# A change to a kernel

A Trainium2 kernel in raw Bass. Each change is traced through the code before it is run; then its result is given, and at the end why.

## The inputs

From the reference program:

~~~python
kernel_name = 'mk_conv_attn_hybrid_d2_conv_nchw384_r4_d7ed9b'
~~~

The reference program's inputs, by name, type and shape:

~~~text
x: float32 [16, 96, 16, 16]
L0_conv_w_i2s: float32 [192, 96, 1, 3]
L0_conv_w_s2s: float32 [192, 48, 1, 3]
L0_conv_w_skip: float32 [96, 48, 1, 1]
L0_conv_b_skip: float32 [96]
L1_attn_Wq: float32 [6, 96, 16]
L1_attn_Wk: float32 [6, 96, 16]
L1_attn_Wv: float32 [6, 96, 16]
L1_attn_Wp: float32 [96, 96]
L1_attn_bp: float32 [96]
L1_ffn_gate_w: float32 [96, 4]
L1_ffn_gate_b: float32 [4]
L1_ffn_w1: float32 [4, 96, 384]
L1_ffn_b1: float32 [4, 384]
L1_ffn_w2: float32 [4, 384, 96]
L1_ffn_b2: float32 [4, 96]
~~~

## The kernel

This version passes the check below. Parts that the changes do not touch are left out, as marked.

~~~python
from contextlib import ExitStack
import concourse.bass as bass
from concourse import mybir
F32 = mybir.dt.float32
F32R = mybir.dt.float32r
BF16 = mybir.dt.bfloat16
ALU = mybir.AluOpType
ACT = mybir.ActivationFunctionType
AX = mybir.AxisListType
B, C, ROWS, W = 16, 96, 16, 16
FEAT = 48
PADW = W + 1
HPADW = W + 2
GATE_M = 64 + FEAT
HALF = B // 2
HC = HALF * W
HEADS, HS = 6, 16
VW = 32
VB = 3 * VW + HS
TT = 128
SPB = 4
BT = SPB * TT
NBLK = B * ROWS * W // BT
STEPS = 2 * ROWS
E, HID = 4, 384
NCH = E * HID // 128
CPE = HID // 128
SCALE = float(C) ** -0.5
GATE_STEPS = 14
HG = (3, 2)
UNITS = [(a, t, h) for a in range(2) for t in range(2) for h in range(0, HEADS, HG[t])]
NU = len(UNITS)
TILE_END = [1 + max(u for u, (a, t, _) in enumerate(UNITS) if 2 * a + t == s) for s in range(SPB)]
FILL = [16, 3, 3, 2, 3, 3, 2, 2, 2, 0]
TAIL = SPB * NCH - sum(FILL)
TAIL_EARLY = min(TAIL, 9)
PT_ON_ACT = (1, 2, 4, 6, 8, 9)
VALUES_AT = {2: (0, 1), 5: (2, 3, 4), 7: (5, 6), 9: (7, 8), NU: (9,)}
NPT = 5
EARLY_T0, EARLY_XT = 1, 4
def hybrid_kernel(nc, x, w_input, w_state, b_skip, wq, wk, wv, wp, bp,
                  gate_w, gate_b, w1, b1, w2, b2, ident, ident_bf, causal_bf, lower, out):
    with ExitStack() as ctx:
        def sb(name, shape, dt=F32):
            return ctx.enter_context(nc.sbuf_tensor(name, shape, dt))
        def bank(name):
            return ctx.enter_context(nc.psum_tensor(name, [128, 512], F32))
        def sem(name):
            return ctx.enter_context(nc.semaphore(name))
        id_sb = sb("id_sb", [128, 128])
# ... lines 51 to 61 left out
        LOW, UP = slice(0, FEAT), slice(64, GATE_M)
# ... lines 63 to 105 left out
        nmax = sb("nmax", [128, 3, HG[0]])
        den = sb("den", [128, 3, HG[0]])
        rden = sb("rden", [128, 3, HG[0]])
        p_sb = sb("p_sb", [128, 3, 512])
        pt_sb = sb("pt_sb", [128, NPT, 512])
        o_t = sb("o_t", [C, TT])
        t1 = sb("t1", [128, SPB, C])
# ... lines 113 to 138 left out
        M = bank("M")
        A = bank("A")
        S = [bank("S0"), bank("S1")]
        T = bank("T")
        F = [bank("F0"), bank("F1"), bank("F2")]
        G = F + [A]
        L1 = [F[0], A, F[1], F[2]]
        L2 = [F[0], F[2], F[1], F[2]]
        K = [M, T]
        def last_chunk(bank):
            return max(c for c in range(NCH) if L1[c % 4] is bank)
        gates_ready = sem("gates_ready")
        skip_ready = sem("skip_ready")
# ... lines 152 to 156 left out
        scores_ready = sem("scores_ready")
        pt_ready = sem("pt_ready")
        av_ready = sem("av_ready")
        proj_ready = sem("proj_ready")
        x2t_ready = sem("x2t_ready")
        route_t_ready = sem("route_t_ready")
        hid_ready = sem("hid_ready")
# ... lines 164 to 171 left out
        exp_done = sem("exp_done")
        ot_done = sem("ot_done")
# ... lines 174 to 186 left out
        rden_done = sem("rden_done")
        pt_done = sem("pt_done")
# ... lines 189 to 192 left out
        x2lo_done = sem("x2lo_done")
        route_dve = sem("route_dve")
        comb = sem("comb")
        scaled = sem("scaled")
# ... lines 197 to 215 left out
        W_REC, W_QK, W_ALL = 2, 3, 8
        N_WIN = 14
        N_ZEROED = 7
        N_WREC = 6
        block = ctx.enter_context(nc.Block())
        def x_row(r0):
            return x_pad[:, bass.ds(r0 * (B * PADW), B * PADW)].rearrange("p (b w) -> p b w", w=PADW)
        KBD = 6 * 16
        TRI = 3 * HS
        def out_parts(slot):
            return [divmod(i, NCH) for i in range(sum(FILL[:slot]), sum(FILL[:slot + 1]))]
        def wait_alone(eng, semaphore, value):
            if not isinstance(value, int):
                value = eng.snap(eng.to_reg(value))
            eng.wait_ge(zeroed, N_ZEROED)
            eng.wait_ge(semaphore, value)
        def skip_out(row, hb):
            return t_cm[:].rearrange("p (b t) -> p b t", t=ROWS * W)[:, hb * HALF:(hb + 1) * HALF, bass.ds(row * W, W)]
        SWAPS = ((0, slice(FEAT, GATE_M), 0), (1, slice(0, 64), 1))
        CROSS = ((0, slice(0, FEAT), 1, slice(64, GATE_M)), (1, slice(64, GATE_M), 0, slice(0, FEAT)))
        def as_f32(ap):
            return ap.bitcast(F32)
        def queries_taken(eng, n, g):
            if isinstance(n, int) and n == 0:
                eng.wait_ge(q_in_first[g], 32)
            else:
                eng.wait_ge(q_in[g], 32 * n)
        def keys_taken(eng, n, a, g):
            if (a, g) != (0, 1):
                eng.wait_ge(kbd_in[a][g], KBD * (n + 1))
            elif isinstance(n, int) and n == 0:
                eng.wait_ge(kbd_in_first, KBD)
            else:
                eng.wait_ge(kbd_in[a][g], KBD * n)
        def load_queries(eng, g, taken, parts=(0, 1)):
            for part in parts:
                eng.dma_start(as_f32(q_st[part * TRI:(part + 1) * TRI, g, :]),
                              as_f32(q_cur[g * TRI:(g + 1) * TRI, part, :])).then_inc(taken[g], 16)
        def load_keys(eng, a, g, n=None):
# ... lines 255 to 258 left out
            for below in ((True, False) if n is not None else (False, True)):
                if n is not None and not below:
                    wait_alone(eng, klo_done, n + 1)
                for i in range(3):
# ... lines 263 to 265 left out
                    else:
                        dst, src = k_bd[i * HS:(i + 1) * HS, a, :, g, i, :], k_cur[rows_h, :, cols]
                    eng.dma_start(as_f32(dst), as_f32(src)).then_inc(taken, 16)
        @block.sync
        def _(sp):
            row = B * PADW
            gates_st = wst_sb[:, 0:4 * GATE_M].rearrange("p (k m) -> p k m", m=GATE_M)
            gates_in = w_state[:, 0:4 * GATE_M].rearrange("p (k m) -> p k m", m=GATE_M)
            for blk, cols, blk_from in SWAPS:
                sp.dma_start(win_sb[:, blk::2, cols], w_input[:, blk_from::2, cols]).then_inc(w_input_in, 16)
            for i, (r0, r1) in enumerate(((0, 2), (2, 4), (4, 10), (10, ROWS))):
                sp.dma_start(x_pad[:, r0 * row:r1 * row], x[:, r0 * row:r1 * row]).then_inc(x_in[i], 16)
                if i == 0:
                    for blk, cols, blk_from in SWAPS:
                        sp.dma_start(gates_st[:, blk::2, cols], gates_in[:, blk_from::2, cols]).then_inc(w_rec_in, 16)
                if i == 1:
                    sp.dma_start(bsk_sb[:], b_skip).then_inc(w_rec_in, 16)
                if i == 3:
                    for dst, src in ((id_sb[:], ident), (idb_sb[:], ident_bf), (causal_sb[:], causal_bf),
                                     (lower_sb[:], lower), (wraw[:, 0:C], wq), (wraw[:, C:2 * C], wk),
                                     (wraw[:, 2 * C:], gate_w), (wv_sb[:], wv), (wp_sb[:], wp), (bp_sb[:], bp),
                                     (gb_sb[:], gate_b), (b1_sb[:], b1), (b2_sb[:], b2), (w2_sb[:], w2)):
                        sp.dma_start(dst, src).then_inc(w_in, 16)
                    sp.dma_start(w1raw, w1).then_inc(w1_in, 16)
            def stage(n):
                sp.dma_start(t_st[:], t_cm[:, bass.ds(n * BT, BT)]).then_inc(t_staged, 16)
            def store_y(n):
                wait_alone(sp, comb, 16 * n + 16)
                sp.dma_start(out[bass.ds(n, 1)].rearrange("a p s c -> p (a s) c"), y_sb[:]).then_inc(y_out, 16)
            def body(n, first=False, store=True, more=True):
                if first:
                    load_keys(sp, 0, 0, n)
                else:
                    wait_alone(sp, scores_ready, NU * n)
                    wait_alone(sp, qlo_done, n + 1)
                    load_queries(sp, 0, q_in)
                    load_queries(sp, 1, q_in)
                    wait_alone(sp, klo_done, n + 1)
                    load_keys(sp, 0, 0)
                    load_keys(sp, 0, 1)
                if store:
                    store_y(n - 2)
                load_keys(sp, 1, 0)
                load_keys(sp, 1, 1)
                if more:
                    wait_alone(sp, tt_ready, n + 2)
                    stage(n + 2)
            sp.wait_ge(zeroed, N_ZEROED)
            sp.wait_ge(t_half, STEPS)
            stage(1)
            body(0, first=True, store=False)
            body(1, store=False)
            with sp.Fori(2, NBLK - 2) as n:
                body(n)
            for n in range(NBLK - 2, NBLK):
                body(n, more=False)
            store_y(NBLK - 2)
            for s0, s1 in ((0, SPB - 1), (SPB - 1, SPB)):
                sp.wait_ge(comb, 16 * (NBLK - 1) + 4 * s1)
                sp.dma_start(out[NBLK - 1, :, s0:s1], y_sb[:, s0:s1]).then_inc(y_out, 16)
            sp.wait_ge(y_out, 16 * (NBLK + 1))
        @block.gpsimd
        def _(pool):
            nc.gpsimd.memset(h_pad[:], 0.0).then_inc(zeroed, 1)
            nc.gpsimd.memset(cell[:], 0.0).then_inc(zeroed, 1)
            nc.gpsimd.memset(as_f32(k_bd[:]), 0.0).then_inc(zeroed, 1)
            nc.gpsimd.memset(v_cur[:], 0.0).then_inc(zeroed, 1)
            nc.gpsimd.memset(nhalf[:], -0.5).then_inc(zeroed, 1)
            nc.gpsimd.memset(as_f32(ones2[:]), 0.0).then_inc(zeroed, 1)
            nc.gpsimd.memset(as_f32(b2hl[:]), 0.0).then_inc(zeroed, 1)
            pool.wait_ge(zeroed, N_ZEROED)
            def rstd1(n):
                wait_alone(pool, ln1_aggr, 4 * n + 4)
                nc.gpsimd.tensor_scalar(ve1[:], mv1[:, :, 1], 1e-5, None, ALU.add).then_inc(rs1_step, 1)
                pool.wait_ge(rs1_step, 2 * n + 1)
                nc.gpsimd.tensor_tensor(rs1[:], ve1[:], nhalf[:], ALU.pow).then_inc(rs1_step, 1)
            def rstd2(n, s):
                wait_alone(pool, ln2_aggr, 4 * n + s + 1)
                nc.gpsimd.tensor_scalar(ve2[:, s:s + 1], mv2[:, s, 1:2], 1e-5, None, ALU.add).then_inc(rs2_step, 1)
                pool.wait_ge(rs2_step, 8 * n + 2 * s + 1)
                nc.gpsimd.tensor_tensor(rs2[:, s:s + 1], ve2[:, s:s + 1], nhalf[:, 0:1], ALU.pow).then_inc(rs2_step, 1)
            def residual(n):
                pool.wait_ge(t0_done, n + 1)
                nc.gpsimd.tensor_tensor(tb[:], t0[:], bp_sb[:].unsqueeze(1).to_broadcast((128, SPB, C)),
                                        ALU.add).then_inc(tb_done, 1)
            def scale(n, u):
                wait_alone(pool, rden_done, NU * n + u + 1)
                _, t, _ = UNITS[u]
                nk = TT * (t + 1)
                for i in range(HG[t]):
                    p = p_sb[:, u % 3, i * nk:(i + 1) * nk]
                    last = nc.gpsimd.tensor_scalar(p, p, rden[:, u % 3, i:i + 1], 1.0, ALU.mult, ALU.mult)
                last.then_inc(scaled, 1)
            def x1_whole(n):
                wait_alone(pool, x1lo_done, n + 1)
                nc.gpsimd.tensor_tensor(x1f[:], as_f32(x1hi[:]), as_f32(x1lo[:]), ALU.add).then_inc(x1f_done, 1)
            def keep_t1(n, first):
                wait_alone(pool, t1_done, 4 * n + 4)
                if not first:
                    wait_alone(pool, comb, 16 * n)
                nc.gpsimd.tensor_copy(t1p[:], t1[:]).then_inc(t1p_done, 1)
            def body(n, first=False, last=False):
                scale(n, 0)
                for j in range(NU):
                    if j + 1 < NU:
                        scale(n, j + 1)
                    if j == EARLY_T0 + 1 and not last:
                        rstd1(n + 1)
                    for s in range(SPB - 1):
                        if j == TILE_END[s] + 1:
                            rstd2(n, s)
                rstd2(n, SPB - 1)
                keep_t1(n, first)
                if not last:
                    residual(n + 1)
                    x1_whole(n + 1)
            pool.wait_ge(w_in, 16 * N_WIN)
            rstd1(0)
            x1_whole(0)
# ... lines 385 to 390 left out
        def take_pt(eng, n, u, first=False):
            t = UNITS[u][1]
            w = HG[t] * (t + 1) * TT
            eng.wait_ge(pt_ready, NU * n + u + 1)
            if u >= NPT or not first:
                eng.wait_ge(av_ready, NU * n + u - NPT + 1)
            copy = nc.scalar.copy if u in PT_ON_ACT else nc.vector.tensor_copy
            copy(pt_sb[:, u % NPT, 0:w], T[:, 0:w]).then_inc(pt_done, 1)
        @block.scalar
        def _(act):
            gates_st = wst_sb[:, 0:4 * GATE_M].rearrange("p (k m) -> p k m", m=GATE_M)
# ... lines 402 to 407 left out
            def cell_gates(m, hb, src):
                act.wait_ge(gates_ready, m + 1)
                nc.scalar.activation(gate[:, hb], src[0:GATE_M, 0:2 * HC].rearrange("p (c n) -> p c n", c=2), ACT.Sigmoid
                                     ).then_inc(gates_done, 1)
            def cell_out(m, hb):
                act.wait_ge(cell_dve, 3 * m + 3)
                nc.scalar.activation(tc_sb[UP, hb], cell[UP, hb], ACT.Tanh).then_inc(cell_tanh, 1)
# ... lines 415 to 421 left out
            act.wait_ge(w_in, 16 * N_WIN)
            nc.scalar.copy(whi[:], wraw[:]).then_inc(w_act, 1)
            def take_t0(n, first=False):
                act.wait_ge(tt_ready, n + 1)
                if not first:
                    act.wait_ge(tb_done, n)
                nc.scalar.copy(t0[:], M[:, 0:SPB * C].rearrange("p (s c) -> p s c", s=SPB)).then_inc(t0_done, 1)
            def take_x1(n):
                act.wait_ge(xt_ready, n + 1)
                nc.scalar.copy(x1hi[:], M[0:C, :]).then_inc(x1hi_done, 1)
            def take_q(n):
                act.wait_ge(q_ready, n + 1)
                nc.scalar.mul(q_cur[:, 0, :], S[0][0:C, :], SCALE).then_inc(qhi_done, 1)
            def take_k(n):
                act.wait_ge(k_ready, n + 1)
                nc.scalar.copy(k_cur[:, 0, :], S[1][0:C, :]).then_inc(khi_done, 1)
            def take_v(n):
                act.wait_ge(v_ready, n + 1)
                nc.scalar.copy(v_cur[:, :, :, 0:3 * VW].rearrange("p s b (u w) -> p s b u w", w=VW)[..., 0:HS],
                               M[:, 0:SPB * C].rearrange("p (s b u d) -> p s b u d", s=SPB, b=2, u=3)
                               ).then_inc(v_done, 1)
            def exps(n, u, first=False):
                act.wait_ge(max_done, NU * n + u + 1)
                if u >= 3 or not first:
                    act.wait_ge(pt_ready, NU * n + u - 2)
                _, t, _ = UNITS[u]
                nk = TT * (t + 1)
                for i in range(HG[t]):
                    last = nc.scalar.activation(p_sb[:, u % 3, i * nk:(i + 1) * nk], S[u % 2][:, i * nk:(i + 1) * nk],
                                                ACT.Exp, bias=nmax[:, u % 3, i:i + 1],
                                                accum_out=den[:, u % 3, i:i + 1])
                last.then_inc(exp_done, 1)
            def heads_out(n, s, first=False):
                act.wait_ge(av_ready, NU * n + TILE_END[s])
                if s or not first:
                    act.wait_ge(proj_ready, 4 * n + s)
                nc.scalar.copy(o_t[:], A[0:C, 0:TT]).then_inc(ot_done, 1)
            def body(n, first=False, last=False):
                if not first:
                    act.wait_ge(route_dve, GATE_STEPS * (n - 1) + 3)
                    nc.scalar.activation(ge[:], gd[:], ACT.Exp).then_inc(route_exp, 1)
                exps(n, 0, first)
                take_v(n)
                exps(n, 1, first)
                for j in range(NU):
                    for s in range(SPB - 1):
                        if j == TILE_END[s]:
                            heads_out(n, s, first)
                    if j in PT_ON_ACT:
                        take_pt(act, n, j, first)
                    if j + 2 < NU:
                        exps(n, j + 2, first)
                    if j == EARLY_T0 and not last:
                        take_t0(n + 1)
                    if j == EARLY_XT and not last:
                        take_x1(n + 1)
                heads_out(n, SPB - 1, first)
                if not last:
                    for a in range(2):
                        for g in range(2):
                            keys_taken(act, n, a, g)
                    for g in range(2):
                        queries_taken(act, n, g)
                    take_q(n + 1)
                    take_k(n + 1)
                act.wait_ge(x2t_ready, n + 1)
                nc.scalar.copy(x2hi[:], T[0:C, :]).then_inc(x2hi_done, 1)
                if not first:
                    act.wait_ge(y_ready, 4 * n)
                for c in range(NCH):
                    act.wait_ge(hid_ready, NCH * n + c + 1)
                    nc.scalar.activation(hid[:, c, :], L1[c % 4][:], ACT.Gelu, bias=b1_sb[:, c:c + 1]
                                         ).then_inc(gelu_done, 1)
# ... lines 495 to 502 left out
            for g in range(2):
                load_queries(act, g, q_in_first, parts=(1,))
            nc.scalar.copy(b2t[:], b2_sb[:]).then_inc(w_act, 1)
            act.wait_ge(w1_in, 16)
            nc.scalar.copy(w1hi[:], w1raw).then_inc(w_act, 1)
            body(0, first=True)
            with act.Fori(1, NBLK - 1) as n:
# ... lines 510 to 514 left out
        def _(dve):
            V = nc.vector
            steps = [0]
            def setup_step(ins):
                steps[0] += 1
                ins.then_inc(w_dve, 1)
# ... lines 521 to 525 left out
            def split_qk_weights():
                dve.wait_ge(w_act, 1)
                setup_step(V.tensor_tensor(wlo[:], wraw[:], as_f32(whi[:]), ALU.subtract))
# ... lines 529 to 539 left out
            def new_cell(m, hb):
                dve.wait_ge(gates_done, m + 1)
                V.tensor_tensor(ig[UP, hb], gate[LOW, hb, 0], gate[LOW, hb, 1], ALU.mult).then_inc(cell_dve, 1)
                V.tensor_tensor(fc[UP, hb], gate[UP, hb, 0], cell[UP, hb], ALU.mult).then_inc(cell_dve, 1)
                dve.wait_ge(cell_dve, 3 * m + 2)
                V.tensor_tensor(cell[UP, hb], fc[UP, hb], ig[UP, hb], ALU.add).then_inc(cell_dve, 1)
# ... lines 546 to 554 left out
            def add_skip(m, hb, row):
                dve.wait_ge(skip_ready, m + 1)
                V.scalar_tensor_tensor(skip_out(row, hb), K[hb][0:C, 0:HC].rearrange("p (b w) -> p b w", w=W),
                                       bsk_sb[:, 0:1], x_row(row)[:, hb * HALF:(hb + 1) * HALF, 1:], ALU.add, ALU.add
                                       ).then_inc(t_half, 1)
# ... lines 560 to 584 left out
            def normalize1(n):
                dve.wait_ge(rs1_step, 2 * n + 2)
                for s in range(SPB):
                    V.tensor_scalar(xh[:, s], t0[:, s], mv1[:, s, 0:1], rs1[:, s:s + 1],
                                    ALU.subtract, ALU.mult).then_inc(xh_done, 1)
            def x1_rest(n):
                dve.wait_ge(x1hi_done, n + 1)
                V.tensor_tensor(x1lo[:], M[0:C, :], as_f32(x1hi[:]), ALU.subtract).then_inc(x1lo_done, 1)
            def q_rest(n):
                dve.wait_ge(qhi_done, n + 1)
                V.scalar_tensor_tensor(q_cur[:, 1, :], S[0][0:C, :], SCALE, as_f32(q_cur[:, 0, :]), ALU.mult, ALU.subtract
                                       ).then_inc(qlo_done, 1)
            def k_rest(n):
                dve.wait_ge(khi_done, n + 1)
                V.tensor_tensor(k_cur[:, 1, :], S[1][0:C, :], as_f32(k_cur[:, 0, :]), ALU.subtract
                                ).then_inc(klo_done, 1)
            def row_max(n, u):
                _, t, _ = UNITS[u]
                nk = TT * (t + 1)
                dve.wait_ge(scores_ready, NU * n + u + 1)
                V.tensor_reduce(nmax[:, u % 3, 0:HG[t]], S[u % 2][:, 0:HG[t] * nk].rearrange("p (h k) -> p h k", k=nk),
                                AX.X, ALU.max, negate=True).then_inc(max_done, 1)
            def recip(n, u):
                dve.wait_ge(exp_done, NU * n + u + 1)
                hg = HG[UNITS[u][1]]
                V.reciprocal(rden[:, u % 3, 0:hg], den[:, u % 3, 0:hg]).then_inc(rden_done, 1)
            def attn_residual(n, s, first=False):
                dve.wait_ge(proj_ready, 4 * n + s + 1)
                dve.wait_ge(tb_done, n + 1)
                if s == 0 and not first:
                    dve.wait_ge(t1p_done, n)
                V.tensor_tensor(t1[:, s], M[:, 0:C], tb[:, s], ALU.add).then_inc(t1_done, 1)
                dve.wait_ge(t1_done, 4 * n + s + 1)
                V.bn_stats(st2[:, s], t1[:, s]).then_inc(ln2_stats, 1)
                wait_alone(dve, ln2_stats, 4 * n + s + 1)
                V.bn_aggr(mv2[:, s], st2[:, s]).then_inc(ln2_aggr, 1)
            def normalize2(n, s):
                dve.wait_ge(rs2_step, 8 * n + 2 * s + 2)
                V.tensor_scalar(xh2[:, s], t1[:, s], mv2[:, s, 0:1], rs2[:, s:s + 1],
                                ALU.subtract, ALU.mult).then_inc(xh2_done, 1)
            def route(n, part):
                base = GATE_STEPS * n
                ej = (128, SPB, E, E)
                of_j = ge[:].unsqueeze(2).to_broadcast(ej)
                of_e = ge[:].unsqueeze(3).to_broadcast(ej)
                if part == 0:
                    dve.wait_ge(route_t_ready, n + 1)
                    V.tensor_tensor(gl[:].rearrange("p s e -> p (s e)"), M[:, 0:SPB * E], gb_sb[:], ALU.add
                                    ).then_inc(route_dve, 1)
                    dve.wait_ge(route_dve, base + 1)
                    V.tensor_reduce(gm[:], gl[:], AX.X, ALU.max).then_inc(route_dve, 1)
                    dve.wait_ge(route_dve, base + 2)
                    V.tensor_tensor(gd[:], gl[:], gm[:].unsqueeze(2).to_broadcast((128, SPB, E)), ALU.subtract
                                    ).then_inc(route_dve, 1)
                    return
                if part == 2:
                    dve.wait_ge(route_dve, base + 9)
                    V.tensor_reduce(gs2[:], gkp[:], AX.X, ALU.add).then_inc(route_dve, 1)
                    V.tensor_reduce(gs[:], ge[:], AX.X, ALU.add).then_inc(route_dve, 1)
                    dve.wait_ge(route_dve, base + 11)
                    V.scalar_tensor_tensor(gdn[:], gs[:], 1e-9, gs2[:], ALU.mult, ALU.add).then_inc(route_dve, 1)
                    dve.wait_ge(route_dve, base + 12)
                    V.reciprocal(grd[:], gdn[:]).then_inc(route_dve, 1)
                    dve.wait_ge(route_dve, base + 13)
                    V.tensor_tensor(gw[:], gkp[:], grd[:].unsqueeze(2).to_broadcast((128, SPB, E)), ALU.mult
                                    ).then_inc(route_dve, 1)
                    dve.wait_ge(route_dve, base + 14)
                    return
                dve.wait_ge(route_exp, n + 1)
                V.tensor_tensor(gtr[:], of_j, of_e, ALU.is_gt).then_inc(route_dve, 1)
                V.tensor_tensor(geq[:], of_j, of_e, ALU.is_equal).then_inc(route_dve, 1)
                dve.wait_ge(route_dve, base + 5)
                V.tensor_tensor(geo[:].rearrange("p s e j -> p s (e j)"), geq[:].rearrange("p s e j -> p s (e j)"),
                                lower_sb[:].unsqueeze(1).to_broadcast((128, SPB, E * E)), ALU.mult).then_inc(route_dve, 1)
                dve.wait_ge(route_dve, base + 6)
                V.tensor_tensor(gbt[:], gtr[:], geo[:], ALU.add).then_inc(route_dve, 1)
                dve.wait_ge(route_dve, base + 7)
                V.tensor_reduce(grk[:], gbt[:], AX.X, ALU.add).then_inc(route_dve, 1)
                dve.wait_ge(route_dve, base + 8)
                V.scalar_tensor_tensor(gkp[:], grk[:], 1.5, ge[:], ALU.is_lt, ALU.mult).then_inc(route_dve, 1)
            def combine(n, s, first):
                dve.wait_ge(y_ready, 4 * n + s + 1)
                dve.wait_ge(t1p_done, n + 1)
                if s == 0 and not first:
                    dve.wait_ge(y_out, 16 * n)
                for e in range(E):
                    if e:
                        dve.wait_ge(comb, 16 * n + 4 * s + e)
                    V.scalar_tensor_tensor(y_sb[:, s], L2[s][:, e * C:(e + 1) * C], gw[:, s, e:e + 1],
                                           t1p[:, s] if e == 0 else y_sb[:, s], ALU.mult, ALU.add).then_inc(comb, 1)
            def body(n, first=False, second=False, last=False):
                if not first:
                    route(n - 1, 1)
                recip(n, 0)
                if first:
                    row_max(0, 1)
                else:
                    route(n - 1, 2)
                for j in range(NU):
                    if j + 2 < NU:
                        row_max(n, j + 2)
                    if j + 1 < NU:
                        recip(n, j + 1)
                    if j not in PT_ON_ACT:
                        take_pt(dve, n, j, first)
                    if j == EARLY_XT + 1 and not last:
                        x1_rest(n + 1)
                    if not first and j:
                        for s, c in out_parts(j - 1):
                            if c == NCH - 1:
                                combine(n - 1, s, second)
                    if not last:
                        if j == EARLY_T0 + 1:
                            norm1(n + 1)
                        if j == EARLY_T0 + 2:
                            normalize1(n + 1)
                    for s in range(SPB - 1):
                        if j == TILE_END[s] + 1:
                            attn_residual(n, s, first)
                        if j == TILE_END[s] + 2:
                            normalize2(n, s)
                attn_residual(n, SPB - 1)
                if not last:
                    q_rest(n + 1)
                normalize2(n, SPB - 1)
                if not last:
                    k_rest(n + 1)
                dve.wait_ge(x2hi_done, n + 1)
                V.tensor_tensor(x2lo[:], T[0:C, :], as_f32(x2hi[:]), ALU.subtract).then_inc(x2lo_done, 1)
                if not first:
                    for s in range(sum(FILL[:-1]) // NCH, SPB):
                        combine(n - 1, s, second)
                route(n, 0)
                if not last:
                    row_max(n + 1, 0)
                    row_max(n + 1, 1)
# ... lines 721 to 737 left out
        def _(pe):
            mm = nc.tensor.matmul
            def split3(dst, hi_l, lo_l, hi_r, lo_r, stop=True, **kw):
                mm(dst, hi_l, hi_r, start=True, stop=False, **kw)
                mm(dst, hi_l, lo_r, start=False, stop=False, **kw)
                return mm(dst, lo_l, hi_r, start=False, stop=stop, **kw)
# ... lines 744 to 762 left out
            def skip(m, hb, fresh=False):
                bs = slice(hb * HALF, (hb + 1) * HALF)
                if not fresh:
                    pe.wait_ge(t_half, m - 1)
                mm(K[hb][0:C, 0:HC], wsk_sb[:], h_pad[:, bs, 1:1 + W], start=True, stop=True).then_inc(skip_ready, 1)
            def half_step(m, q, row, fresh=False, more=True):
                state_part(m, q)
                skip(m - 2, q % 2, fresh)
                if more:
                    input_part(m + 2, (q + 2) % 4, row + 1)
# ... lines 773 to 788 left out
            def keep_clock(count):
                for _ in range(count):
                    mm(F[0][:, 0:HG[0] * TT], idb_sb[:], causal_sb[:], start=True, stop=True)
# ... lines 792 to 805 left out
            def channels_first(n):
                for s in range(SPB):
                    pe.wait_ge(xh_done, 4 * n + s + 1)
                    last = nc.tensor.transpose(M[0:C, s * TT:(s + 1) * TT], xh[:, s], id_sb[:])
                last.then_inc(xt_ready, 1)
            def project_q(n):
                pe.wait_ge(x1lo_done, n + 1)
                split3(S[0][0:C, :], whi[:, 0:C], wlo[:, 0:C], x1hi[:], x1lo[:]).then_inc(q_ready, 1)
            def project_k(n):
                split3(S[1][0:C, :], whi[:, C:2 * C], wlo[:, C:2 * C], x1hi[:], x1lo[:]).then_inc(k_ready, 1)
            def project_v(n):
                pe.wait_ge(x1f_done, n + 1)
                for s in range(SPB):
                    last = mm(M[:, s * C:(s + 1) * C], x1f[:, s * TT:(s + 1) * TT], wv_sb[:], start=True, stop=True)
                last.then_inc(v_ready, 1)
            def scores(n, u):
                a, t, h0 = UNITS[u]
                nh, nk, s = HG[t], TT * (t + 1), 2 * a + t
                if u >= 2:
                    pe.wait_ge(exp_done, NU * n + u - 1)
                elif u == 0:
                    pe.wait_ge(qlo_done, n + 1)
                    pe.wait_ge(klo_done, n + 1)
                if u < 2:
                    queries_taken(pe, n, u)
                if t == 0:
                    keys_taken(pe, n, a, h0 // 3)
                dst = S[u % 2][:, 0:nh * nk].rearrange("p (h k) -> p h k", k=nk)
                ts = slice(s * TT, (s + 1) * TT)
                for g in range(h0 // 3, (h0 + nh - 1) // 3 + 1):
                    i0, i1 = max(h0 - 3 * g, 0), min(h0 + nh - 3 * g, 3)
                    d = dst[:, 3 * g + i0 - h0:3 * g + i1 - h0]
                    mm(d, q_st[:, g, ts], k_bd[:, a, 0, g, i0:i1, 0:nk], start=(3 * g + i0 == h0), stop=False,
                       skip_group_check=True)
                    mm(d, q_st[:, g, ts], k_bd[:, a, 1, g, i0:i1, 0:nk], start=False, stop=False,
                       skip_group_check=True)
                mm(dst[:, :, nk - TT:nk], idb_sb[:], causal_sb[:, 0:nh, :], start=False, stop=True, skip_group_check=True
                   ).then_inc(scores_ready, 1)
            def probs_t(n, u, first=False):
                pe.wait_ge(scaled, NU * n + u + 1)
                if u:
                    pe.wait_ge(pt_done, NU * n + u)
                elif not first:
                    pe.wait_ge(x2lo_done, n)
                t = UNITS[u][1]
                for i in range(HG[t] * (t + 1)):
                    last = nc.tensor.transpose(T[:, i * TT:(i + 1) * TT], p_sb[:, u % 3, i * TT:(i + 1) * TT], id_sb[:])
                last.then_inc(pt_ready, 1)
            def values(n, u, first=False):
                a, t, h0 = UNITS[u]
                s = 2 * a + t
                pe.wait_ge(pt_done, NU * n + u + 1)
                if u == 0:
                    pe.wait_ge(v_done, n + 1)
                if h0 == 0:
                    if s or not first:
                        pe.wait_ge(ot_done, 4 * n + s)
                    if s == 0 and not first:
                        pe.wait_ge(gelu_done, NCH * (n - 1) + last_chunk(A) + 1)
                for kt in range(t + 1):
                    for i in range(HG[t]):
                        h = h0 + i
                        c0 = (i * (t + 1) + kt) * TT
                        v = v_cur[:, 2 * a + kt].rearrange("p b w -> p (b w)")[:, h * VW:(h + 1) * VW]
                        last = mm(A[VW * (h % 3):VW * (h % 3) + VW, 0:TT], v, pt_sb[:, u % NPT, c0:c0 + TT],
                                  start=(kt == 0 and h < 3), stop=(kt == t and h >= 3), skip_group_check=True)
                last.then_inc(av_ready, 1)
            def project_out(n, s):
                pe.wait_ge(ot_done, 4 * n + s + 1)
                mm(M[:, 0:C], o_t[:], wp_sb[:], start=True, stop=True).then_inc(proj_ready, 1)
            def expert_out(n, parts):
                for s, c in parts:
                    dst = L2[s]
                    if c == 0:
                        if s == 3:
                            pe.wait_ge(comb, 16 * n + 8)
                        else:
                            pe.wait_ge(gelu_done, NCH * n + last_chunk(dst) + 1)
                        mm(dst[:, 0:E * C], ones2[:], b2hl[:], start=True, stop=False, skip_group_check=True)
                    if s == 0:
                        pe.wait_ge(gelu_done, NCH * n + c + 1)
                    e = c // CPE
                    last = mm(dst[:, e * C:(e + 1) * C], hid[:, c, s * TT:(s + 1) * TT], w2_sb[:, c],
                              start=False, stop=(c == NCH - 1), skip_group_check=True)
                    if c == NCH - 1:
                        last.then_inc(y_ready, 1)
            def expert_hidden(n, chunks, first):
                for c in chunks:
                    if c >= 4:
                        pe.wait_ge(gelu_done, NCH * n + c - 3)
                    elif c == 1:
                        pe.wait_ge(ot_done, 4 * n + 4)
                    elif not first:
                        pe.wait_ge(comb, 16 * n - 16 + 4 * (c + 1))
                    cs = slice(c * 128, (c + 1) * 128)
                    dst = L1[c % 4][:]
                    mm(dst, w1hi[:, cs], x2hi[:], start=True, stop=False)
                    mm(dst, w1lo[:, cs], x2hi[:], start=False, stop=False)
                    if c == 0:
                        pe.wait_ge(x2lo_done, n + 1)
                    mm(dst, w1hi[:, cs], x2lo[:], start=False, stop=True).then_inc(hid_ready, 1)
            def route_logits(n):
                for s in range(SPB):
                    ts = slice(s * TT, (s + 1) * TT)
                    last = split3(M[:, s * E:(s + 1) * E], x2hi[:, ts], x2lo[:, ts], whi[:, 2 * C:2 * C + E],
                                  wlo[:, 2 * C:2 * C + E], skip_group_check=True)
                last.then_inc(route_t_ready, 1)
            def body(n, first=False, last=False):
                tail = [divmod(i, NCH) for i in range(SPB * NCH - TAIL, SPB * NCH)]
                for j in range(NU):
# ... lines 916 to 919 left out
                            expert_out(n - 1, out_parts(j))
                        for u in VALUES_AT.get(j, ()):
                            values(n, u, first)
                    else:
                        start = [] if first else out_parts(0)
                        expert_out(n - 1, start[:NCH])
                        scores(n, 2)
# ... lines 927 to 948 left out
                if not last:
                    pe.wait_ge(exp_done, NU * n + NU)
                    project_q(n + 1)
                for u in VALUES_AT[NU]:
                    values(n, u, first)
                if not last:
                    project_k(n + 1)
                pe.wait_ge(t1_done, 4 * n + 3)
                project_out(n, SPB - 1)
                if not first:
                    expert_out(n - 1, tail[0:TAIL_EARLY])
                if first:
                    keep_clock(16)
                pe.wait_ge(xh2_done, 4 * n + 4)
                pe.wait_ge(pt_done, NU * n + NU)
                for s in range(SPB):
                    ins = nc.tensor.transpose(T[0:C, s * TT:(s + 1) * TT], xh2[:, s], id_sb[:])
                ins.then_inc(x2t_ready, 1)
                if not first:
                    expert_out(n - 1, tail[TAIL_EARLY:])
                if first:
                    pe.wait_ge(w_dve, W_ALL)
                pe.wait_ge(x2hi_done, n + 1)
                expert_hidden(n, range(0, 3), first)
                pe.wait_ge(t1_done, 4 * n + 4)
                route_logits(n)
# ... lines 975 to 994 left out
            for dst, cols, ready in ((S[1], slice(C, 2 * C), k_ready), (S[0], slice(0, C), q_ready)):
                mm(dst[0:C, :], whi[:, cols], x1lo[:], start=False, stop=True).then_inc(ready, 1)
            project_v(0)
            keep_clock(16)
# ... lines 999 to 1007 left out
def kernel(x, L0_conv_w_i2s, L0_conv_w_s2s, L0_conv_w_skip, L0_conv_b_skip, L1_attn_Wq, L1_attn_Wk, L1_attn_Wv,
# ... lines 1009 to 1015 left out
    GROUP = 3
# ... lines 1017 to 1050 left out
    a["gate_b"] = np.broadcast_to(np.tile(np.asarray(L1_ffn_gate_b), SPB), (128, SPB * E))
# ... lines 1052 to 1064 left out
    for name, v in a.items():
        v = np.ascontiguousarray(v)
        arrays[f"in_{name}"] = v
        args[name] = nc.dram_tensor(f"in_{name}", v.shape, mybir.dt.from_np(v.dtype), kind="ExternalInput").ap()
    args["out"] = nc.dram_tensor("out_y", (NBLK, 128, SPB, C), F32, kind="ExternalOutput").ap()
# ... lines 1070 to 1074 left out
~~~

## The check

Each version is built for the chip and then run in the instruction-level simulator with its race detector on. The run must end, and the outputs must be finite and agree with the reference within bounds. A version can fail by a data race, a semaphore race, a deadlock, NaN or inf, wrong values, a read of memory that it has not written, or a refusal by the build. The simulator fills memory that was never written with NaN and refuses most reads of bytes that still belong to an earlier tile.

## Change 1, to the kernel above

~~~diff
--- before.py
+++ after.py
@@ -35,6 +35,7 @@
 TAIL = SPB * NCH - sum(FILL)
 TAIL_EARLY = min(TAIL, 9)
 PT_ON_ACT = (1, 2, 4, 6, 8, 9)
+PT_ON_ACT_FIRST = (1, 4, 7, 9)
 VALUES_AT = {2: (0, 1), 5: (2, 3, 4), 7: (5, 6), 9: (7, 8), NU: (9,)}
 NPT = 5
 EARLY_T0, EARLY_XT = 1, 4
@@ -106,6 +107,10 @@
         nmax = sb("nmax", [128, 3, HG[0]])
         den = sb("den", [128, 3, HG[0]])
         rden = sb("rden", [128, 3, HG[0]])
+        den_f = sb("den_f", [128, 2, HEADS])
+        rden_f = sb("rden_f", [128, 2, HEADS])
+        rden_c = sb("rden_c", [128, HEADS, HS])
+        rden_t = sb("rden_t", [C, TT])
         p_sb = sb("p_sb", [128, 3, 512])
         pt_sb = sb("pt_sb", [128, NPT, 512])
         o_t = sb("o_t", [C, TT])
@@ -145,6 +150,9 @@
         L1 = [F[0], A, F[1], F[2]]
         L2 = [F[0], F[2], F[1], F[2]]
         K = [M, T]
+        S_FIRST = S + [F[0]]
+        T_FIRST = [T, F[1]]
+        R = F[2]
         def last_chunk(bank):
             return max(c for c in range(NCH) if L1[c % 4] is bank)
         gates_ready = sem("gates_ready")
@@ -157,6 +165,11 @@
         scores_ready = sem("scores_ready")
         pt_ready = sem("pt_ready")
         av_ready = sem("av_ready")
+        spread_ready = sem("spread_ready")
+        spread_done = sem("spread_done")
+        rden_spread = sem("rden_spread")
+        rden_f_done = sem("rden_f_done")
+        pt_f_done = [sem("pt_f_done0"), sem("pt_f_done1")]
         proj_ready = sem("proj_ready")
         x2t_ready = sem("x2t_ready")
         route_t_ready = sem("route_t_ready")
@@ -235,6 +248,16 @@
         CROSS = ((0, slice(0, FEAT), 1, slice(64, GATE_M)), (1, slice(64, GATE_M), 0, slice(0, FEAT)))
         def as_f32(ap):
             return ap.bitcast(F32)
+        def row_of(h):
+            return 2 * (h % 3) + h // 3
+        def is_first(n):
+            return isinstance(n, int) and n == 0
+        def pt_on_act(n, u):
+            return u in (PT_ON_ACT_FIRST if is_first(n) else PT_ON_ACT)
+        def s_bank(n, u):
+            return S_FIRST[u % 3] if is_first(n) else S[u % 2]
+        def t_bank(n, u):
+            return T_FIRST[u % 2] if is_first(n) else T
         def queries_taken(eng, n, g):
             if isinstance(n, int) and n == 0:
                 eng.wait_ge(q_in_first[g], 32)
@@ -349,7 +372,7 @@
                 nc.gpsimd.tensor_tensor(tb[:], t0[:], bp_sb[:].unsqueeze(1).to_broadcast((128, SPB, C)),
                                         ALU.add).then_inc(tb_done, 1)
             def scale(n, u):
-                wait_alone(pool, rden_done, NU * n + u + 1)
+                wait_alone(pool, rden_done, NU * n + u + 1 - NU)
                 _, t, _ = UNITS[u]
                 nk = TT * (t + 1)
                 for i in range(HG[t]):
@@ -359,15 +382,26 @@
             def x1_whole(n):
                 wait_alone(pool, x1lo_done, n + 1)
                 nc.gpsimd.tensor_tensor(x1f[:], as_f32(x1hi[:]), as_f32(x1lo[:]), ALU.add).then_inc(x1f_done, 1)
+            def spread(s):
+                pool.wait_ge(rden_f_done, s + 1)
+                if s:
+                    pool.wait_ge(spread_ready, s)
+                nc.gpsimd.tensor_copy(rden_c[:], rden_f[:, s % 2].unsqueeze(2).to_broadcast((128, HEADS, HS))
+                                      ).then_inc(rden_spread, 1)
             def keep_t1(n, first):
                 wait_alone(pool, t1_done, 4 * n + 4)
                 if not first:
                     wait_alone(pool, comb, 16 * n)
                 nc.gpsimd.tensor_copy(t1p[:], t1[:]).then_inc(t1p_done, 1)
             def body(n, first=False, last=False):
-                scale(n, 0)
+                if not first:
+                    scale(n, 0)
                 for j in range(NU):
-                    if j + 1 < NU:
+                    if first:
+                        for s in range(SPB):
+                            if j + 1 == TILE_END[s]:
+                                spread(s)
+                    elif j + 1 < NU:
                         scale(n, j + 1)
                     if j == EARLY_T0 + 1 and not last:
                         rstd1(n + 1)
@@ -394,8 +428,9 @@
             eng.wait_ge(pt_ready, NU * n + u + 1)
             if u >= NPT or not first:
                 eng.wait_ge(av_ready, NU * n + u - NPT + 1)
-            copy = nc.scalar.copy if u in PT_ON_ACT else nc.vector.tensor_copy
-            copy(pt_sb[:, u % NPT, 0:w], T[:, 0:w]).then_inc(pt_done, 1)
+            copy = nc.scalar.copy if pt_on_act(n, u) else nc.vector.tensor_copy
+            done = pt_f_done[u % 2] if is_first(n) else pt_done
+            copy(pt_sb[:, u % NPT, 0:w], t_bank(n, u)[:, 0:w]).then_inc(done, 1)
         @block.scalar
         def _(act):
             gates_st = wst_sb[:, 0:4 * GATE_M].rearrange("p (k m) -> p k m", m=GATE_M)
@@ -444,18 +479,27 @@
                 act.wait_ge(max_done, NU * n + u + 1)
                 if u >= 3 or not first:
                     act.wait_ge(pt_ready, NU * n + u - 2)
-                _, t, _ = UNITS[u]
+                a, t, h0 = UNITS[u]
+                s = 2 * a + t
                 nk = TT * (t + 1)
+                if first and h0 == 0 and s > 1:
+                    act.wait_ge(rden_f_done, s - 1)
                 for i in range(HG[t]):
-                    last = nc.scalar.activation(p_sb[:, u % 3, i * nk:(i + 1) * nk], S[u % 2][:, i * nk:(i + 1) * nk],
-                                                ACT.Exp, bias=nmax[:, u % 3, i:i + 1],
-                                                accum_out=den[:, u % 3, i:i + 1])
+                    row = row_of(h0 + i)
+                    total = den_f[:, s % 2, row:row + 1] if first else den[:, u % 3, i:i + 1]
+                    last = nc.scalar.activation(p_sb[:, u % 3, i * nk:(i + 1) * nk],
+                                                s_bank(n, u)[:, i * nk:(i + 1) * nk],
+                                                ACT.Exp, bias=nmax[:, u % 3, i:i + 1], accum_out=total)
                 last.then_inc(exp_done, 1)
-            def heads_out(n, s, first=False):
+            def heads_out(n, s):
                 act.wait_ge(av_ready, NU * n + TILE_END[s])
-                if s or not first:
-                    act.wait_ge(proj_ready, 4 * n + s)
+                act.wait_ge(proj_ready, 4 * n + s)
                 nc.scalar.copy(o_t[:], A[0:C, 0:TT]).then_inc(ot_done, 1)
+            def take_spread(s):
+                act.wait_ge(spread_ready, s + 1)
+                if s:
+                    act.wait_ge(ot_done, s)
+                nc.scalar.copy(rden_t[:], R[0:C, 0:TT]).then_inc(spread_done, 1)
             def body(n, first=False, last=False):
                 if not first:
                     act.wait_ge(route_dve, GATE_STEPS * (n - 1) + 3)
@@ -465,17 +509,23 @@
                 exps(n, 1, first)
                 for j in range(NU):
                     for s in range(SPB - 1):
-                        if j == TILE_END[s]:
-                            heads_out(n, s, first)
-                    if j in PT_ON_ACT:
+                        if j == TILE_END[s] and not first:
+                            heads_out(n, s)
+                    if pt_on_act(n, j):
                         take_pt(act, n, j, first)
                     if j + 2 < NU:
                         exps(n, j + 2, first)
+                    for s in range(SPB - 1):
+                        if j == TILE_END[s] and first:
+                            take_spread(s)
                     if j == EARLY_T0 and not last:
                         take_t0(n + 1)
                     if j == EARLY_XT and not last:
                         take_x1(n + 1)
-                heads_out(n, SPB - 1, first)
+                if first:
+                    take_spread(SPB - 1)
+                else:
+                    heads_out(n, SPB - 1)
                 if not last:
                     for a in range(2):
                         for g in range(2):
@@ -602,12 +652,21 @@
                 _, t, _ = UNITS[u]
                 nk = TT * (t + 1)
                 dve.wait_ge(scores_ready, NU * n + u + 1)
-                V.tensor_reduce(nmax[:, u % 3, 0:HG[t]], S[u % 2][:, 0:HG[t] * nk].rearrange("p (h k) -> p h k", k=nk),
+                V.tensor_reduce(nmax[:, u % 3, 0:HG[t]], s_bank(n, u)[:, 0:HG[t] * nk].rearrange("p (h k) -> p h k", k=nk),
                                 AX.X, ALU.max, negate=True).then_inc(max_done, 1)
             def recip(n, u):
                 dve.wait_ge(exp_done, NU * n + u + 1)
                 hg = HG[UNITS[u][1]]
                 V.reciprocal(rden[:, u % 3, 0:hg], den[:, u % 3, 0:hg]).then_inc(rden_done, 1)
+            def recip_tile(s):
+                dve.wait_ge(exp_done, TILE_END[s])
+                V.reciprocal(rden_f[:, s % 2], den_f[:, s % 2]).then_inc(rden_f_done, 1)
+            def heads_scaled(s):
+                dve.wait_ge(av_ready, TILE_END[s])
+                if s:
+                    dve.wait_ge(proj_ready, s)
+                dve.wait_ge(spread_done, s + 1)
+                V.tensor_tensor(o_t[:], A[0:C, 0:TT], rden_t[:], ALU.mult).then_inc(ot_done, 1)
             def attn_residual(n, s, first=False):
                 dve.wait_ge(proj_ready, 4 * n + s + 1)
                 dve.wait_ge(tb_done, n + 1)
@@ -675,18 +734,24 @@
             def body(n, first=False, second=False, last=False):
                 if not first:
                     route(n - 1, 1)
-                recip(n, 0)
                 if first:
                     row_max(0, 1)
                 else:
+                    recip(n, 0)
                     route(n - 1, 2)
                 for j in range(NU):
                     if j + 2 < NU:
                         row_max(n, j + 2)
-                    if j + 1 < NU:
+                    if j + 1 < NU and not first:
                         recip(n, j + 1)
-                    if j not in PT_ON_ACT:
+                    if not pt_on_act(n, j):
                         take_pt(dve, n, j, first)
+                    if first:
+                        for s in range(SPB):
+                            if j + 1 == TILE_END[s]:
+                                recip_tile(s)
+                            if j == TILE_END[s]:
+                                heads_scaled(s)
                     if j == EARLY_XT + 1 and not last:
                         x1_rest(n + 1)
                     if not first and j:
@@ -703,6 +768,8 @@
                             attn_residual(n, s, first)
                         if j == TILE_END[s] + 2:
                             normalize2(n, s)
+                if first:
+                    heads_scaled(SPB - 1)
                 attn_residual(n, SPB - 1)
                 if not last:
                     q_rest(n + 1)
@@ -821,8 +888,10 @@
             def scores(n, u):
                 a, t, h0 = UNITS[u]
                 nh, nk, s = HG[t], TT * (t + 1), 2 * a + t
-                if u >= 2:
+                if u >= 2 and not is_first(n):
                     pe.wait_ge(exp_done, NU * n + u - 1)
+                elif u >= 3:
+                    pe.wait_ge(exp_done, u - 2)
                 elif u == 0:
                     pe.wait_ge(qlo_done, n + 1)
                     pe.wait_ge(klo_done, n + 1)
@@ -830,7 +899,7 @@
                     queries_taken(pe, n, u)
                 if t == 0:
                     keys_taken(pe, n, a, h0 // 3)
-                dst = S[u % 2][:, 0:nh * nk].rearrange("p (h k) -> p h k", k=nk)
+                dst = s_bank(n, u)[:, 0:nh * nk].rearrange("p (h k) -> p h k", k=nk)
                 ts = slice(s * TT, (s + 1) * TT)
                 for g in range(h0 // 3, (h0 + nh - 1) // 3 + 1):
                     i0, i1 = max(h0 - 3 * g, 0), min(h0 + nh - 3 * g, 3)
@@ -842,19 +911,27 @@
                 mm(dst[:, :, nk - TT:nk], idb_sb[:], causal_sb[:, 0:nh, :], start=False, stop=True, skip_group_check=True
                    ).then_inc(scores_ready, 1)
             def probs_t(n, u, first=False):
-                pe.wait_ge(scaled, NU * n + u + 1)
-                if u:
-                    pe.wait_ge(pt_done, NU * n + u)
-                elif not first:
-                    pe.wait_ge(x2lo_done, n)
+                if first:
+                    pe.wait_ge(exp_done, u + 1)
+                    if u >= 2:
+                        pe.wait_ge(pt_f_done[u % 2], u // 2)
+                else:
+                    pe.wait_ge(scaled, NU * n + u + 1 - NU)
+                    if u:
+                        pe.wait_ge(pt_done, NU * n + u - NU)
+                    else:
+                        pe.wait_ge(x2lo_done, n)
                 t = UNITS[u][1]
                 for i in range(HG[t] * (t + 1)):
-                    last = nc.tensor.transpose(T[:, i * TT:(i + 1) * TT], p_sb[:, u % 3, i * TT:(i + 1) * TT], id_sb[:])
+                    last = nc.tensor.transpose(t_bank(n, u)[:, i * TT:(i + 1) * TT], p_sb[:, u % 3, i * TT:(i + 1) * TT], id_sb[:])
                 last.then_inc(pt_ready, 1)
             def values(n, u, first=False):
                 a, t, h0 = UNITS[u]
                 s = 2 * a + t
-                pe.wait_ge(pt_done, NU * n + u + 1)
+                if first:
+                    pe.wait_ge(pt_f_done[u % 2], u // 2 + 1)
+                else:
+                    pe.wait_ge(pt_done, NU * n + u + 1 - NU)
                 if u == 0:
                     pe.wait_ge(v_done, n + 1)
                 if h0 == 0:
@@ -870,6 +947,12 @@
                         last = mm(A[VW * (h % 3):VW * (h % 3) + VW, 0:TT], v, pt_sb[:, u % NPT, c0:c0 + TT],
                                   start=(kt == 0 and h < 3), stop=(kt == t and h >= 3), skip_group_check=True)
                 last.then_inc(av_ready, 1)
+            def turn_sums(s):
+                pe.wait_ge(rden_spread, s + 1)
+                if s:
+                    pe.wait_ge(spread_done, s)
+                nc.tensor.transpose(R[0:C, 0:TT], rden_c[:].rearrange("p r d -> p (r d)"), id_sb[:]
+                                    ).then_inc(spread_ready, 1)
             def project_out(n, s):
                 pe.wait_ge(ot_done, 4 * n + s + 1)
                 mm(M[:, 0:C], o_t[:], wp_sb[:], start=True, stop=True).then_inc(proj_ready, 1)
@@ -920,6 +1003,9 @@
                             expert_out(n - 1, out_parts(j))
                         for u in VALUES_AT.get(j, ()):
                             values(n, u, first)
+                        for s in range(SPB - 1):
+                            if first and j == TILE_END[s]:
+                                turn_sums(s)
                     else:
                         start = [] if first else out_parts(0)
                         expert_out(n - 1, start[:NCH])
@@ -951,6 +1037,8 @@
                     project_q(n + 1)
                 for u in VALUES_AT[NU]:
                     values(n, u, first)
+                if first:
+                    turn_sums(SPB - 1)
                 if not last:
                     project_k(n + 1)
                 pe.wait_ge(t1_done, 4 * n + 3)
@@ -958,9 +1046,14 @@
                 if not first:
                     expert_out(n - 1, tail[0:TAIL_EARLY])
                 if first:
+                    pe.wait_ge(exp_done, NU)
                     keep_clock(16)
                 pe.wait_ge(xh2_done, 4 * n + 4)
-                pe.wait_ge(pt_done, NU * n + NU)
+                if first:
+                    for done in pt_f_done:
+                        pe.wait_ge(done, NU // 2)
+                else:
+                    pe.wait_ge(pt_done, NU * n)
                 for s in range(SPB):
                     ins = nc.tensor.transpose(T[0:C, s * TT:(s + 1) * TT], xh2[:, s], id_sb[:])
                 ins.then_inc(x2t_ready, 1)
@@ -968,6 +1061,7 @@
                     expert_out(n - 1, tail[TAIL_EARLY:])
                 if first:
                     pe.wait_ge(w_dve, W_ALL)
+                    pe.wait_ge(spread_done, SPB)
                 pe.wait_ge(x2hi_done, n + 1)
                 expert_hidden(n, range(0, 3), first)
                 pe.wait_ge(t1_done, 4 * n + 4)
~~~

### Trace

1. Hunks in order.
- New `PT_ON_ACT_FIRST`.
- SBUF `den_f`, `rden_f` [128,2,6], `rden_c` [128,6,16], `rden_t` [96,128]: 48+48+384+512 = 992 bytes per partition.
- Banks: `S_FIRST` = S0,S1,F0; `T_FIRST` = T,F1; `R` = F2. Six new semaphores; helpers keyed on `is_first(n)`.
- Pool: `scale` wait lowered by NU; `spread` added; block 0 skips `scale`.
- `take_pt`: bank and semaphore by block.
- ACT: `exps` sums into `den_f`; `heads_out` skipped in block 0; `take_spread` added.
- DVE: `recip_tile`, `heads_scaled` (A × `rden_t` into `o_t`); block 0 skips `recip`.
- PE: waits in `scores`, `probs_t`, `values`; `turn_sums`; waits before `keep_clock`, x2 transposes and `expert_hidden`.

2. Constants. HG=(3,2) gives units 0..9 with (a,t,h0): 0=(0,0,0), 1=(0,0,3), 2..4=(0,1,0/2/4), 5,6=(1,0,·), 7..9=(1,1,·). NU=10, TILE_END=[2,5,7,10].

3. Is the scaling mathematically aligned? `values` puts head h at A partitions 32*(h%3). The v slice `h*VW` in a row with VB=112: h=0 takes columns 0..31, values in 0..15. h=3 takes 96..127, where 96..111 are zeros and 112..127 are b=1,u=0. h=4 takes 128..159 with values at 144..159. So head h sits at 32*(h%3)+16*(h//3), which is 16*`row_of(h)`. Rows for h=0..5 are 0,2,4,1,3,5, all written in each tile. `rden_c` flattened is [128 queries, 96]; its transpose is [96,128], matching `A[0:C, 0:TT]`. Dividing after the value product is linear, so the values match.

4. Scores over three banks. Unit 3 reuses S0; `wait_ge(exp_done, u - 2)` = 1 means exp of unit 0 is finished. Unit 9 waits 7, exp of unit 6. Unit 2 in F0 has no wait; earlier `keep_clock` writes to F0 are on PE, where matmuls complete in order per the Trainium skill (TensorE page). Does `nmax[u%3]` survive? `row_max(u)` follows scores u, which waited for exp u-3, the last reader. At the seam, scores (1,0) follow `project_q(1)`, behind `exp_done` 10. Closed.

5. p_sb: exps(u) for u≥3 waits pt_ready u-2, transposition of u-3. Could exps(1,0) overwrite slot 0 (unit 9) with only pt_ready 8? `max_done` 11 needs scores (1,0). PE issues those after the unit 9 transposes, since block 0 body ends before them. Closed through PE order.

6. Transposed banks. Even units use T, odd use F1. `probs_t(2)` waits pt_f_done0≥1 (unit 0); `probs_t(9)` waits pt_f_done1≥4 (units 1,3,5,7). Can increments from two engines satisfy a wait wrongly? pt_f_done0 has units 0,2,6,8 on DVE and 4 on ACT. Copy u needs pt_ready u+1, which needed the previous same-parity copy, so each semaphore is serial. `values(9)` waits 5. Before `T` is reused, both are ≥5. A single pt_done would not have had this chain; the split provides it.

7. pt_sb: copy 5 waits av_ready 1, copy 9 waits 5; slot u%5 is free. In block 1, copy 0 waits av_ready 6. Good.

8. Denominator slots. exps of unit 5 (tile 2) waits rden_f_done 1, unit 7 waits 2; the `den_f` slot was read. `recip_tile(s)` waits exp_done TILE_END[s]: 2,5,7,10. Does `recip_tile(2)` overwrite `rden_f[:,0]` under `spread(0)`? DVE ran `heads_scaled(0)` at j=2, waiting spread_done 1, which follows spread_ready 1 and rden_spread 1. `heads_scaled(1)` at j=5 covers `recip_tile(3)` at j=9. Closed.

9. `rden_c`: `spread(s)` waits spread_ready s. R: `turn_sums(s)` waits spread_done s. `rden_t`: `take_spread(s)` waits ot_done s. `o_t`: DVE waits proj_ready s. A: the next tile's `values` waits ot_done s. All adjacent reuses are fenced.

10. The removed ACT `heads_out` also carried order. Might `project_out(0)` overwrite M before `take_t0(1)` read it? Previously ot_done from ACT followed ACT j=1. Now ot_done comes from DVE, but after spread_done 1, issued by ACT at j=2 after `take_t0`. For tile 1, `take_spread(1)` at j=5 follows `take_x1` at j=4. ACT is strict FIFO; the order survives. Other M waits of the PE lie in omitted lines.

11. Deadlock trace. PE j=2: `values(0,1)` need copies 0 (DVE j=0) and 1 (ACT j=1). `turn_sums(0)` needs DVE j=1, whose `row_max(3)` needs an earlier score, then Pool spread(0). ACT reaches `take_spread(0)` after exps 4. PE j=5: recip_tile(1) at DVE j=4 needs exps 4 and row_max(6). DVE j=3 precedes it: normalize1 needs Pool rstd1(1), which Pool reaches after spread(0); attn_residual needs proj_ready 1. Pool's j=3 rstd2 is fed by DVE j=3 before Pool j=4 spread(1). ACT exps 7 needs rden_f_done 2, DVE j=4. Tile 2: recip_tile(2) at DVE j=6 precedes the PE's j=7 wait. Tail: Pool spread(3) at j=9, PE `values(9)` then `turn_sums(3)`, ACT `take_spread(3)` after copy 9, DVE `heads_scaled(3)`, then PE `project_out(3)`. No cycle, subject to PE placement of scores and probs_t in omitted lines.

12. Bank conflicts at the end of block 0. `keep_clock` on F0 is behind exp_done 10. Chunk 0 F0 likewise; chunk 1 (A) waits ot_done 4; chunk 2 (F1) follows both pt_f_done≥5; chunk 3 (F2) follows spread_done 4. Any filler inside omitted PE lines is unseen.

13. Later counters. Block 1 `scale(1,0)` waits rden_done 1, first `recip(1,0)`. `scaled` and `pt_done` start there too: `probs_t(1,1)` waits pt_done 1, and its x2 transposes use pt_done NU*1+NU? Correction: the edited line is `wait_ge(pt_done, NU * n)` = 10 at n=1, exactly ten copies. `probs_t(1,0)` keeps x2lo_done 1. ot_done passes from DVE (1..4) to ACT (5..), ordered by proj_ready 4.

14. Legality. `heads_scaled` has one PSUM input and one SBUF input, both starting at partition 0. Pool `spread` touches SBUF only. ACT reads PSUM R. The fp32 transpose fits one bank.

15. No fault found. The riskiest access is PE's reuse of R=F2, T_FIRST[1]=F1 and F0; `pe.wait_ge(spread_done, SPB)`, the two `pt_f_done` waits and exp_done 10 close it. Residual doubt is in omitted PE lines. A pass is expected.

Verdict before the run: it passes the check (chance of passing: 84 in 100).

### Result

The version passed the check. It also gave the right result on a Trainium2 chip.

## Why change 1 passed

A near version failed with a semaphore race:

~~~text
SemaphoreRace: Activation (I-727) increments semaphore 142:pt_done from 1 to 2 and is not ordered after PE (I-2500)'s wait for it >= 1, which can be met by DVE (I-1303) (incremented it to 1) and also by this update: on hardware the wait may pass after either.
~~~

From that version to this one (the hunks that bear on the fault; 5 others are left out):

~~~diff
--- before.py
+++ after.py
@@ -169,4 +170,5 @@
         rden_spread = sem("rden_spread")
         rden_f_done = sem("rden_f_done")
+        pt_f_done = [sem("pt_f_done0"), sem("pt_f_done1")]
         proj_ready = sem("proj_ready")
         x2t_ready = sem("x2t_ready")
@@ -425,6 +429,7 @@
             if u >= NPT or not first:
                 eng.wait_ge(av_ready, NU * n + u - NPT + 1)
-            copy = nc.scalar.copy if u in PT_ON_ACT else nc.vector.tensor_copy
-            copy(pt_sb[:, u % NPT, 0:w], t_bank(n, u)[:, 0:w]).then_inc(pt_done, 1)
+            copy = nc.scalar.copy if pt_on_act(n, u) else nc.vector.tensor_copy
+            done = pt_f_done[u % 2] if is_first(n) else pt_done
+            copy(pt_sb[:, u % NPT, 0:w], t_bank(n, u)[:, 0:w]).then_inc(done, 1)
         @block.scalar
         def _(act):
@@ -910,9 +915,9 @@
                     pe.wait_ge(exp_done, u + 1)
                     if u >= 2:
-                        pe.wait_ge(pt_done, u - 1)
+                        pe.wait_ge(pt_f_done[u % 2], u // 2)
                 else:
                     pe.wait_ge(scaled, NU * n + u + 1 - NU)
                     if u:
-                        pe.wait_ge(pt_done, NU * n + u)
+                        pe.wait_ge(pt_done, NU * n + u - NU)
                     else:
                         pe.wait_ge(x2lo_done, n)
@@ -924,5 +929,8 @@
                 a, t, h0 = UNITS[u]
                 s = 2 * a + t
-                pe.wait_ge(pt_done, NU * n + u + 1)
+                if first:
+                    pe.wait_ge(pt_f_done[u % 2], u // 2 + 1)
+                else:
+                    pe.wait_ge(pt_done, NU * n + u + 1 - NU)
                 if u == 0:
                     pe.wait_ge(v_done, n + 1)
~~~

The fragile place is the first block's copies out of two banks. `probs_t` has no copy wait for units 0 and 1, so copy 0 (DVE, from `T`) and copy 1 (ACT, from F1) can be in flight together.

In the near version both incremented `pt_done`. The message says that PE's wait for >= 1 can be met by DVE I-1303 or by Activation I-727. The PE instruction is likely `values(0, 0)`. If copy 1 alone met it, `values` could read an unfinished `pt_sb` slot. That outcome on a chip was not run.

`done = pt_f_done[u % 2] if is_first(n) else pt_done` gives each bank its own count. Before transposing unit u >= 2, `pe.wait_ge(pt_f_done[u % 2], u // 2)` requires every earlier copy of that parity. Copy u needs `pt_ready` u + 1, so same-parity increments are ordered even where the engine changes: units 2, 4, 6 go DVE, ACT, DVE. The earlier kernel had the same chain with one bank: `probs_t` u waited for `pt_done` u.

The rule comes from the message: an increment that a wait does not count, but that could meet it in place of one that it counts, must be ordered after the wait or after the increments that it counts.

The trace in hindsight. Step 6 decided it: each parity's copies are serial, and "A single pt_done would not have had this chain". The reason in step 5, that the body of block 0 "ends before them", rests on left-out PE lines and is likely false: the printed j = 0 branch of the PE's body goes to `scores(n, 2)`, and the DVE's body n ends with `row_max(n + 1, 0)`, so `scores` for units 0 and 1 of block 1 are likely issued inside the body of block 0. A printed line closes it: `scores` with u = 0 waits `klo_done` 2, which needs `project_k(1)`, issued after `values(0, 9)` and hence after copy 9. Steps 10, 11, 12 and 15 also lean on left-out PE lines. Step 4 does not show earlier readers of F0. The simulator pass settles these doubts for the checked run, and the chip run gave the right result.

To carry over. When a second PSUM bank lets copies on two engines overlap, check every wait on their shared semaphore for which copies can meet it. One count per bank is sound when each bank's next producer waits for that bank's previous copy.
